# A change to a kernel

A Trainium2 kernel in Tile for eight cores. Each change is traced through the code before it is run; then its result is given, and at the end why.

## The inputs

From the reference program:

~~~python
kernel_name = 'mk_seq_postln_d2_jaxref_r8_ff1b58'
~~~

The reference program's inputs, by name, type and shape, before any split over the cores:

~~~text
L0_attn_x: bfloat16 [2, 512, 512]
L0_attn_wq: bfloat16 [512, 4096]
L0_attn_wk: bfloat16 [512, 1024]
L0_attn_wv: bfloat16 [512, 1024]
L0_attn_wo: bfloat16 [4096, 512]
L0_ffn_w1: bfloat16 [1792, 512]
L0_ffn_mean_w1: bfloat16 [1792, 512]
L0_ffn_w2: bfloat16 [512, 1792]
L0_ffn_mean_w2: bfloat16 [512, 1792]
L0_ffn_w3: bfloat16 [1792, 512]
L0_ffn_mean_w3: bfloat16 [1792, 512]
L1_attn_Wq: bfloat16 [512, 512]
L1_attn_Wk: bfloat16 [128, 512]
L1_attn_Wv: bfloat16 [128, 512]
L1_attn_Wo: bfloat16 [512, 512]
L1_ffn_Wg: bfloat16 [1376, 512]
L1_ffn_Wu: bfloat16 [1376, 512]
L1_ffn_Wd: bfloat16 [512, 1376]
L1_ffn_ag: bfloat16 [1376]
L1_ffn_au: bfloat16 [1376]
L1_ffn_ad: bfloat16 [512]
~~~

## The kernel

This version passes the check below. Parts that the changes do not touch are left out, as marked.

~~~python
import math
import ml_dtypes
import numpy as np
import concourse.bass as bass
from concourse import mybir
from concourse.kernels.custom_comms import mesh
BF = mybir.dt.bfloat16
F32 = mybir.dt.float32
I32 = mybir.dt.int32
U8 = mybir.dt.uint32
ALU = mybir.AluOpType
AF = mybir.ActivationFunctionType
AX = mybir.AxisListType
DEBUG = False
DUMPS = []
A8 = ("core_a", "core_b", "hbm")
GROUPS = [list(range(8))]
NPASS = 4
NEG = -1e30
LAG = 4
WARM0, WARM1, WARM2 = 6, 16, 10
FILL_AT = (4, 8, 11)
# ... lines 23 to 43 left out
def _normal_quantile(p):
    from statistics import NormalDist
    nd = NormalDist()
    return np.vectorize(nd.inv_cdf)(p)
# ... lines 48 to 54 left out
    mask = np.concatenate([m256, m256], 1)
# ... lines 56 to 75 left out
    def ex(a):
        a = np.broadcast_to(a[:, None, :, None], (128, 2, 3, 4))
        return a.reshape(128, 24)
    ft = [cos1, sin1, ex(z), ex(g), ex(1.0 / npre), ex(np.sqrt(npre) * 1.1), ex(n), np.broadcast_to(np.arange(1, 25)[None, :], (128, 24))]
    return bt, np.concatenate(ft, 1).astype(np.float32)
def kernel(tc, ins, outs):
    nc = tc.nc
    V, S, P, T = nc.vector, nc.scalar, nc.gpsimd, nc.tensor
# ... lines 84 to 86 left out
    def dump(name, ap, dt=F32):
        if not DEBUG:
            return
        d = nc.dram_tensor("dbg_" + name, list(ap.shape), ap.dtype)
        nc.sync.dma_start(out=d[:], in_=ap)
        DUMPS.append("dbg_" + name)
    def allgather(out_ap, in_ap):
        mesh.tile_mesh_allgather_device(tc, out_ap, in_ap, "R p f -> S p R f", replica_groups=GROUPS)
    def alltoall(out_ap, in_ap):
        mesh.tile_mesh_alltoall_device(tc, out_ap, in_ap, replica_groups=GROUPS)
    keep = tc.alloc_tile_pool(name="keep", bufs=1)
    bt = keep.tile([128, bt_np.shape[1]], BF, name="bt")
    ft = keep.tile([128, ft_np.shape[1]], F32, name="ft")
# ... lines 100 to 112 left out
    iota8 = cnt_t[:, 0:8]
    ones_f = keep.tile([128, 128], F32, name="ones_f")
    V.memset(ones_f[:], 1.0)
    cvec = keep.tile([128, 2], BF, name="cvec")
    V.memset(cvec[:, 0:1], 1.0)
    V.memset(cvec[:, 1:2], 0.5)
    mhalf = keep.tile([128, 1], F32, name="mhalf")
    V.memset(mhalf[:], -0.5)
    xres = keep.tile([128, 512], BF, name="xres")
    allB = keep.tile([128, 8, 4, 160], BF, name="allB")
    mineC = keep.tile([128, 2, 4, 172], BF, name="mineC")
    mineD = keep.tile([86, 2, 512], BF, name="mineD")
    qaT = keep.tile([128, 8, 4, 32], BF, name="qaT")
    qaM = keep.tile([128, 8, 4, 32], BF, name="qaM")
    ka = keep.tile([128, 8, 4, 32], BF, name="ka")
    vA = keep.tile([128, 8, 17], BF, name="vA")
# ... lines 129 to 133 left out
    zer = keep.tile([128, 272], BF, name="zer")
    P.memset(zer[:], 0.0)
    lnp = tc.alloc_tile_pool(name="lnp", bufs=1)
    late = []
    def layernorm(ysrc, res, nm, want_f32=True):
        s = lnp.tile([128, 512], F32, name=nm + "s", tag="lns")
        V.tensor_tensor(out=s[:], in0=ysrc, in1=res, op=ALU.add)
        st = lnp.tile([128, 6], F32, name=nm + "st", tag="lnst")
        V.bn_stats(out=st[:], in_=s[:])
        mv = lnp.tile([128, 2], F32, name=nm + "mv", tag="lnmv")
        V.bn_aggr(out=mv[:], in_=st[:])
        ve = lnp.tile([128, 1], F32, name=nm + "ve", tag="lnve")
        V.tensor_scalar(out=ve[:], in0=mv[:, 1:2], scalar1=1e-5, scalar2=None, op0=ALU.add)
        rs = lnp.tile([128, 1], F32, name=nm + "rs", tag="lnrs")
        rs_ins = P.tensor_tensor(out=rs[:], in0=ve[:], in1=mhalf[:], op=ALU.pow)
        late.append(rs_ins.ins)
        xb = lnp.tile([128, 512], BF, name=nm + "xb", tag="xb", bufs=2)
        V.tensor_scalar(out=xb[:], in0=s[:], scalar1=mv[:, 0:1], scalar2=rs[:], op0=ALU.subtract, op1=ALU.mult)
        xf = None
        if want_f32:
            xf = lnp.tile([128, 512], F32, name=nm + "xf", tag="xf", bufs=2)
            V.tensor_scalar(out=xf[:], in0=s[:], scalar1=mv[:, 0:1], scalar2=rs[:], op0=ALU.subtract, op1=ALU.mult)
        return xb, xf
    L0 = tc.alloc_tile_pool(name="l0", bufs=1)
    allA = [L0.tile([128, 8, 4, 224], BF, name=f"allA{i}") for i in range(2)]
    allW2 = L0.tile([112, 8, 2, 512], BF, name="allW2")
    L0w = tc.alloc_tile_pool(name="l0w", bufs=2)
    psA = tc.alloc_tile_pool(name="psA", bufs=6, space=bass.MemoryType.PSUM)
    psT = tc.alloc_tile_pool(name="psT", bufs=2, space=bass.MemoryType.PSUM)
    def pa(nm):
        return psA.tile([128, 512], F32, name=nm, tag="A")
    def pt(nm):
        return psT.tile([128, 1024], BF, name=nm, tag="T")
    def transpose(out, in_):
        n = in_.shape[0]
        T.transpose(out, in_, ident[:n, :n])
    wsrc = L0w.tile([128, 512], BF, name="wsrc", tag="raw")
    V.memset(wsrc[:], 0.0)
    wps = pa("warm0")
    for i in range(WARM0):
        T.matmul(wps[:], lhsT=wsrc[:, 0:128], rhs=wsrc[:], start=True, stop=True)
    last_mm = []
    def stay_warm(n, nm):
        with tc.issue_after(last_mm[-1]):
            wt = pa("warm" + nm)
            for _ in range(n):
                T.matmul(wt[:], lhsT=ident, rhs=xres[:], start=True, stop=True)
    x_in = ins["L0_attn_x"]
    x_sb = L0.tile([128, 8, 512], BF, name="x_sb", tag="xo1")
    nc.sync.dma_start(out=bt[:, 0:128], in_=bt_d[:, 0:128])
    nc.sync.dma_start(out=x_sb[:, 0:4, :], in_=x_in[0].rearrange("(j p) h -> p j h", p=128))
    wk = L0.tile([128, 4, 128], BF, name="wk")
    nc.sync.dma_start(out=wk[:], in_=ins["L0_attn_wk"][:].rearrange("(a p) n -> p a n", p=128))
    wq = L0.tile([128, 4, 512], BF, name="wq")
    nc.sync.dma_start(out=wq[:], in_=ins["L0_attn_wq"][:].rearrange("(a p) n -> p a n", p=128))
    nc.sync.dma_start(out=bt[:, 128:], in_=bt_d[:, 128:])
    wv = L0.tile([128, 4, 128], BF, name="wv")
# ... lines 191 to 193 left out
    for nm in ("w1", "w3"):
        pair = []
        for pre in ("L0_ffn_", "L0_ffn_mean_"):
            t = L0.tile([112, 2, 512], BF, name=pre + nm)
            nc.sync.dma_start(out=t[:], in_=ins[pre + nm][:].rearrange("(c p) h -> p c h", p=112))
            pair.append(t[:].rearrange("p c h -> p (c h)"))
        wraw.append(pair)
    pair = []
    for pre in ("L0_ffn_", "L0_ffn_mean_"):
        t = L0.tile([128, 4, 224], BF, name=pre + "w2")
        nc.sync.dma_start(out=t[:], in_=ins[pre + "w2"][:].rearrange("(a p) i -> p a i", p=128))
        pair.append(t[:].rearrange("p a i -> p (a i)"))
    wraw.append(pair)
    w1qkv = L0.tile([96, 512], BF, name="w1qkv")
    nc.sync.dma_start(out=w1qkv[0:64, :], in_=ins["L1_attn_Wq"][:])
    nc.sync.dma_start(out=w1qkv[64:80, :], in_=ins["L1_attn_Wk"][:])
    nc.sync.dma_start(out=w1qkv[80:96, :], in_=ins["L1_attn_Wv"][:])
    w1o = L0.tile([64, 512], BF, name="w1o")
# ... lines 212 to 214 left out
    wo = L0.tile([128, 32, 512], BF, name="wo")
    def load_wo(c):
        nc.sync.dma_start(out=wo[:, 8 * c:8 * c + 8, :],
                          in_=ins["L0_attn_wo"][1024 * c:1024 * c + 1024, :].rearrange("(a p) n -> p a n", p=128))
# ... lines 219 to 221 left out
    wd = L0.tile([128, 4, 172], BF, name="wd")
    ad = L0.tile([128, 4], BF, name="ad")
    nc.sync.dma_start(out=ft[:], in_=ft_d[:])
    def load_l1():
        for wn, an in (("L1_ffn_Wg", "L1_ffn_ag"), ("L1_ffn_Wu", "L1_ffn_au")):
            t = L0.tile([86, 2, 512], BF, name=wn)
            V.tensor_copy(out=t[0:1, 0, 0:1], in_=mineB[0:1, 0, 0:1])
            nc.sync.dma_start(out=t[:], in_=ins[wn][:].rearrange("(c p) h -> p c h", p=86))
            a = L0.tile([86, 2], BF, name=an)
            nc.sync.dma_start(out=a[:], in_=ins[an][:].rearrange("(c p) -> p c", p=86))
            gu.append((t, a))
        nc.sync.dma_start(out=wd[:], in_=ins["L1_ffn_Wd"][:].rearrange("(a p) i -> p a i", p=128))
        nc.sync.dma_start(out=ad[:], in_=ins["L1_ffn_ad"][:].rearrange("(a p) -> p a", p=128))
    xT = L0.tile([128, 4, 1024], BF, name="xT")
    def x_transpose(b):
        for kp in range(2):
# ... lines 238 to 244 left out
            if kp == 0:
                S.copy(out=dst, in_=src)
            else:
                V.tensor_copy(out=dst, in_=src)
    qT = [[L0.tile([128, 512], BF, name=f"qT{h}{b}") for b in range(2)] for h in range(4)]
    kT = [L0.tile([128, 512], BF, name=f"kT{b}") for b in range(2)]
    vS = [L0.tile([128, 4, 128], BF, name=f"vS{b}") for b in range(2)]
    def proj_rope(w_ap, b, dst, nm, eng=P):
        acc = pa("qa" + nm)
        for kc in range(4):
            T.matmul(acc[:], lhsT=w_ap[:, kc, :], rhs=xT[:, kc, 512 * b:512 * b + 512], start=kc == 0, stop=kc == 3)
        raw = L0w.tile([128, 512], BF, name="raw" + nm, tag="raw")
        S.copy(out=raw[:], in_=acc[:])
        t1 = L0w.tile([128, 512], BF, name="t1" + nm, tag="t1")
        eng.tensor_tensor(out=t1[:], in0=raw[:], in1=cos0, op=ALU.mult)
        t2 = L0w.tile([128, 512], BF, name="t2" + nm, tag="t2")
        V.tensor_tensor(out=t2[0:64, :], in0=raw[64:128, :], in1=sin0[64:128, :], op=ALU.mult)
        V.tensor_tensor(out=t2[64:128, :], in0=raw[0:64, :], in1=sin0[0:64, :], op=ALU.mult)
        V.tensor_tensor(out=dst, in0=t1[:], in1=t2[:], op=ALU.add)
    def proj_k(b):
        proj_rope(wk[:], b, kT[b][:], f"k{b}")
    def proj_q(b, h):
        proj_rope(wq[:, :, 128 * h:128 * h + 128], b, qT[h][b][:], f"q{b}{h}", V if h >= 2 else P)
    def proj_v(b):
        acc = pa(f"v{b}")
        for j in range(4):
            for kc in range(4):
                T.matmul(acc[:, 128 * j:128 * j + 128], lhsT=xT[:, kc, (4 * b + j) * 128:(4 * b + j) * 128 + 128],
                         rhs=wv[:, kc, :], start=kc == 0, stop=kc == 3)
        S.copy(out=vS[b][:], in_=acc[:].rearrange("p (j d) -> p j d", j=4))
    oT = [L0.tile([128, 8, 256], BF, name=f"oT{i}") for i in range(2)]
    sm = 128.0 ** -0.5
    def unit_a(u):
        hp, blk = u // 8, u % 8
        b, j = blk // 4, blk % 4
        w0 = 128 if j == 0 else 0
        W = 256 - w0
        k0 = max(j - 1, 0) * 128
        pP = L0w.tile([128, 2, 256], BF, name=f"pP{u}", tag="pP", bufs=4)
        st = L0w.tile([128, 8], F32, name=f"st{u}", tag="st", bufs=5)
        s = pa(f"s{u}")
        s2 = s[:].rearrange("p (h k) -> p h k", h=2)[:, :, w0:256]
        m2 = mask0.rearrange("p (h k) -> p h k", h=2)[:, :, w0:256]
        T.matmul(s2, lhsT=ident, rhs=m2, start=True, stop=False)
        for hh in range(2):
            T.matmul(s2[:, hh, :], lhsT=qT[2 * hp + hh][b][:, j * 128:j * 128 + 128],
                     rhs=kT[b][:, k0:k0 + W], start=False, stop=hh == 1)
        V.reduce_max(out=st[:, 0:2], in_=s2, axis=AX.X)
        V.tensor_scalar(out=st[:, 2:4], in0=st[:, 0:2], scalar1=-sm, scalar2=None, op0=ALU.mult)
        for hh in range(2):
            S.activation(out=pP[:, hh, 0:W], in_=s2[:, hh, :], func=AF.Exp, scale=sm,
                         bias=st[:, 2 + hh:3 + hh], accum_out=st[:, 4 + hh:5 + hh])
        return pP, st
    def unit_b(u, ctx):
        pP, st = ctx
        hp, blk = u // 8, u % 8
        b, j = blk // 4, blk % 4
        W = 128 if j == 0 else 256
        kb0 = max(j - 1, 0)
        V.reciprocal(out=st[:, 6:8], in_=st[:, 4:6])
        dg = L0w.tile([128, 2, 128], BF, name=f"dg{u}", tag="dg", bufs=3)
# ... lines 306 to 308 left out
        t = psT.tile([128, 512], F32, name=f"pt{u}", tag="T")
        for hh in range(2):
            for kb in range(nkb):
                i = kb * 2 + hh
                T.matmul(t[:, i * 128:i * 128 + 128], lhsT=pP[:, hh, kb * 128:kb * 128 + 128], rhs=dg[:, hh, :], start=True, stop=True)
        pTs = L0w.tile([128, 2, 256], BF, name=f"pTs{u}", tag="pTs", bufs=3)
        S.copy(out=pTs[:, 0:nkb, :], in_=t[:, 0:nkb * 256].rearrange("p (k t) -> p k t", k=nkb))
        return pTs
    def unit_c(u, pTs):
        hp, blk = u // 8, u % 8
        b, j = blk // 4, blk % 4
        nkb = 1 if j == 0 else 2
        kb0 = max(j - 1, 0)
        oacc = pa(f"o{u}")
        for kb in range(nkb):
            mm = T.matmul(oacc[:, 0:256], lhsT=vS[b][:, kb0 + kb, :], rhs=pTs[:, kb, :], start=kb == 0, stop=kb == nkb - 1)
        last_mm.append(mm.ins)
        V.tensor_copy(out=oT[hp][:, blk, :], in_=oacc[:, 0:256])
    part = keep.tile([128, 4], F32, name="part")
    V.memset(part[:], 0.0)
    def prep_diff(i):
        w, m = wraw[i]
        P.tensor_tensor(out=w, in0=w, in1=m, op=ALU.subtract)
    def prep_abs(i):
        w, m = wraw[i]
        np_, nf = w.shape
        junk = L0w.tile([128, 1024], BF, name=f"junk{i}", tag="junk", bufs=1)
        S.activation(out=junk[:np_, :nf], in_=w, func=AF.Abs, accum_out=part[:np_, i:i + 1])
    def prep_sign(i):
        S.activation(out=wraw[i][0], in_=wraw[i][0], func=AF.Sign)
    coef = keep.tile([128, 4], F32, name="coef")
    parts = keep.tile([128, 8, 4], F32, name="parts")
    def gather_coef():
        allgather(parts[:], part[:])
    def prep_coef():
        psum_ = keep.tile([128, 4], F32, name="psum_")
        V.reduce_sum(out=psum_[:], in_=parts[:].rearrange("p r f -> p f r"), axis=AX.X)
        cp = pa("cps")
        T.matmul(cp[:, 0:4], lhsT=ones_f[:], rhs=psum_[:], start=True, stop=True)
        V.tensor_scalar(out=coef[:], in0=cp[:, 0:4], scalar1=1.0 / (1792 * 512), scalar2=None, op0=ALU.mult)
    mineA = [L0.tile([128, 4, 224], BF, name=f"mineA{i}") for i in range(2)]
    def prep_a(i):
        w, m = wraw[i]
        wb = w.rearrange("p (c h) -> p c h", c=2)
        V.scalar_tensor_tensor(out=w, in0=w, scalar=coef[:112, i:i + 1], in1=m, op0=ALU.mult, op1=ALU.add)
        t = pt(f"wbt{i}")
        tv = t[:, 0:896].rearrange("p (k c) -> p k c", k=4)
        for c in range(2):
            for kc in range(4):
                transpose(tv[:, kc, c * 112:c * 112 + 112], wb[:, c, kc * 128:kc * 128 + 128])
        S.copy(out=mineA[i][:], in_=tv)
        allgather(allA[i][:].rearrange("p r k c -> p r (k c)"), mineA[i][:].rearrange("p k c -> p (k c)"))
    mineW2 = L0.tile([112, 2, 512], BF, name="mineW2")
    def prep_w2():
        w, m = wraw[2]
        w2b = w.rearrange("p (a i) -> p a i", a=4)
        V.scalar_tensor_tensor(out=w, in0=w, scalar=coef[:, 2:3], in1=m, op0=ALU.mult, op1=ALU.add)
        t = pt("w2bt")
        tv = t[:112, :].rearrange("p (c h) -> p c h", c=2)
        for c in range(2):
            for a in range(4):
                transpose(tv[:, c, a * 128:a * 128 + 128], w2b[:, a, c * 112:c * 112 + 112])
        S.copy(out=mineW2[:], in_=tv)
    mineB = L0.tile([128, 4, 160], BF, name="mineB")
    def prep_b():
        t = pt("wB")
        tv = t[:, 0:640].rearrange("p (k c) -> p k c", k=4)
        for kc in range(4):
            transpose(tv[:, kc, 0:96], w1qkv[:, kc * 128:kc * 128 + 128])
            transpose(tv[:, kc, 96:160], w1o[:, kc * 128:kc * 128 + 128])
        V.tensor_copy(out=mineB[:], in_=tv)
    def scale_c(i):
        w, a = gu[i]
        af = L0.tile([86, 2], F32, name=f"af{i}")
        P.tensor_copy(out=af[:], in_=a[:])
        for c in range(2):
            P.tensor_scalar(out=w[:, c, :], in0=w[:, c, :], scalar1=af[:, c:c + 1], scalar2=None, op0=ALU.mult)
    def prep_c(i):
        w, a = gu[i]
        t = pt(f"wC{i}")
        tv = t[:, 0:688].rearrange("p (k c) -> p k c", k=4)
        for c in range(2):
            for kc in range(4):
                transpose(tv[:, kc, c * 86:c * 86 + 86], w[:, c, kc * 128:kc * 128 + 128])
        S.copy(out=mineC[:, i], in_=tv)
    def scale_d():
        adf = L0.tile([128, 4], F32, name="adf")
        P.tensor_copy(out=adf[:], in_=ad[:])
        for a in range(4):
            P.tensor_scalar(out=wd[:, a, :], in0=wd[:, a, :], scalar1=adf[:, a:a + 1], scalar2=None, op0=ALU.mult)
    def prep_d():
        t = pt("wD")
        tv = t[:86, :].rearrange("p (c h) -> p c h", c=2)
        for c in range(2):
            for a in range(4):
                transpose(tv[:, c, a * 128:a * 128 + 128], wd[:, a, c * 86:c * 86 + 86])
        V.tensor_copy(out=mineD[:], in_=tv)
# ... lines 406 to 410 left out
    fillers = {
        0: [lambda: x_transpose(1), lambda: proj_k(1)],
        1: [lambda: prep_diff(0), lambda: proj_q(1, 0), lambda: prep_abs(0), lambda: proj_q(1, 1)],
        2: [lambda: prep_diff(1), lambda: proj_v(1), lambda: prep_abs(1), lambda: prep_diff(2)],
        3: [lambda: prep_abs(2), gather_coef, lambda: proj_q(0, 2)],
        4: [lambda: proj_q(0, 3), lambda: prep_sign(0)],
        5: [lambda: proj_q(1, 2), lambda: prep_sign(1), prep_coef],
        6: [lambda: prep_a(0), lambda: proj_q(1, 3)],
        7: [lambda: prep_a(1), lambda: prep_sign(2)],
        9: [prep_w2],
        11: [prep_b],
        13: [load_l1],
    }
    oR = L0.tile([128, 2, 8, 256], BF, name="oR", tag="xo1")
    ctxs = {}
    pts = {}
    DEPTH = 3
    y = None
    def out_proj(hp, R):
        for hh in range(2):
            mm = T.matmul(y[:], lhsT=oR[:, hp, R, 128 * hh:128 * hh + 128], rhs=wo[:, 4 * R + 2 * hp + hh, :],
                     start=hp == 0 and R == 0 and hh == 0, stop=hp == 1 and R == 7 and hh == 1)
            last_mm.append(mm.ins)
    for u in range(DEPTH):
        ctxs[u] = unit_a(u)
# ... lines 436 to 450 left out
    L0w = tc.alloc_tile_pool(name="l0f", bufs=1)
# ... lines 452 to 460 left out
    def rowT(xb, nm, pool):
        t = pt("xt" + nm)
        for kc in range(4):
            transpose(t[:, kc * 128:kc * 128 + 128], xb[:, kc * 128:kc * 128 + 128])
        xt = pool.tile([128, 4, 128], BF, name="xt" + nm, tag="xt")
        V.tensor_copy(out=xt[:], in_=t[:, 0:512].rearrange("p (k t) -> p k t", k=4))
        return xt
    def ffn(xt, GU, DN, pc, nm, pool):
        hT = pool.tile([128, 16, 128], BF, name="hT" + nm, tag="hT")
        for g4 in range(4):
            pg = []
            for i in range(2):
                acc = pa(f"f{nm}{g4}{i}")
                for c4 in range(4):
                    R, c = (g4 * 4 + c4) // 2, (g4 * 4 + c4) % 2
                    for kc in range(4):
                        T.matmul(acc[:pc, c4 * 128:c4 * 128 + 128], lhsT=GU(i)[:, R, kc, c * pc:c * pc + pc],
                                 rhs=xt[:, kc, :], start=kc == 0, stop=kc == 3)
                pg.append(acc)
            th = pool.tile([128, 512], BF, name=f"th{nm}{g4}", tag="th")
            S.activation(out=th[:pc, :], in_=pg[0][:pc, :], func=AF.Tanh, scale=0.5)
            a = pool.tile([128, 512], F32, name=f"a{nm}{g4}", tag="ffa")
            V.scalar_tensor_tensor(out=a[:pc, :], in0=th[:pc, :], scalar=1.0, in1=pg[0][:pc, :], op0=ALU.add, op1=ALU.mult)
            V.scalar_tensor_tensor(out=hT[:pc, 4 * g4:4 * g4 + 4, :].rearrange("p c t -> p (c t)"), in0=a[:pc, :],
                                   scalar=0.5, in1=pg[1][:pc, :], op0=ALU.mult, op1=ALU.mult)
        yy = pa("y" + nm)
        for ch in range(16):
            mm = T.matmul(yy[:], lhsT=hT[:pc, ch, :], rhs=DN[:, ch // 2, ch % 2, :], start=ch == 0, stop=ch == 15)
            last_mm.append(mm.ins)
        return yy
    xt1 = rowT(x1b, "1", L0w)
    y = ffn(xt1, lambda i: allA[i], allW2, 112, "f0", L0w)
    stay_warm(12, "c")
    x2b, x2f = layernorm(y[:], x1f[:], "x2")
# ... lines 495 to 501 left out
    qkvs = L1s.tile([128, 8, 96], BF, name="qkvs")
    for half in range(2):
        acc = pa(f"qkv{half}")
        av = acc[:, 0:384].rearrange("p (r c) -> p r c", r=4)
        for kc in range(4):
            mm = T.matmul(av, lhsT=xt2[:, kc, :], rhs=allB[:, 4 * half:4 * half + 4, kc, 0:96], start=kc == 0, stop=kc == 3)
            last_mm.append(mm.ins)
        if half == 0:
            S.copy(out=qkvs[:, 0:4, :], in_=av)
        else:
            V.tensor_copy(out=qkvs[:, 4:8, :], in_=av)
    qkv = L1s.tile([128, 8, 96], BF, name="qkv")
# ... lines 514 to 523 left out
    L1 = tc.alloc_tile_pool(name="l1", bufs=1)
    L1w = tc.alloc_tile_pool(name="l1w", bufs=2)
    L1m = tc.alloc_tile_pool(name="l1m", bufs=14)
    psD = tc.alloc_tile_pool(name="psD", bufs=1, space=bass.MemoryType.PSUM)
    psC = tc.alloc_tile_pool(name="psC", bufs=2, space=bass.MemoryType.PSUM)
    def pD(nm, tag="A"):
        return psD.tile([128, 512], F32, name=nm, tag=tag, bufs=4 if tag == "A" else 2)
    def pC(nm):
        return psC.tile([128, 512], F32, name=nm, tag="C")
    allC = L1.tile([128, 8, 2, 4, 172], BF, name="allC")
    allD = L1.tile([86, 8, 2, 512], BF, name="allD")
    X = qkv[:, :, 0:80].rearrange("p r (h d) -> p r h d", h=5)
    cb = cos1.unsqueeze(2).to_broadcast([128, 8, 5, 16])
    sb_lo = sin1[:, :, 0:8].unsqueeze(2).to_broadcast([128, 8, 5, 8])
    sb_hi = sin1[:, :, 8:16].unsqueeze(2).to_broadcast([128, 8, 5, 8])
    r1 = L1.tile([128, 8, 5, 16], F32, name="r1")
    r2 = L1.tile([128, 8, 5, 16], F32, name="r2")
    V.tensor_tensor(out=r1[:], in0=X, in1=cb, op=ALU.mult)
    P.tensor_tensor(out=r2[:, :, :, 0:8], in0=X[:, :, :, 8:16], in1=sb_lo, op=ALU.mult)
    V.tensor_tensor(out=r2[:, :, :, 8:16], in0=X[:, :, :, 0:8], in1=sb_hi, op=ALU.mult)
    V.tensor_tensor(out=qaM[:, :, :, 0:16], in0=r1[:, :, 0:4, :], in1=r2[:, :, 0:4, :], op=ALU.add)
    V.tensor_tensor(out=ka[:, :, :, 0:16], in0=r1[:, :, 4:5, :].to_broadcast([128, 8, 4, 16]),
                    in1=r2[:, :, 4:5, :].to_broadcast([128, 8, 4, 16]), op=ALU.add)
    P.tensor_copy(out=qaT[:, :, :, 0:16], in_=qaM[:, :, :, 0:16])
    P.tensor_copy(out=vA[:, :, 0:16], in_=qkv[:, :, 80:96])
    vH = L1.tile([128, 8, 17], BF, name="vH")
    P.tensor_scalar(out=vH[:], in0=vA[:], scalar1=0.5, scalar2=None, op0=ALU.mult)
    def tr_blocks(src, blks, nm, dst, eng):
        t = psD.tile([128, 1024], BF, name=nm, tag="A", bufs=4)
        n = len(blks)
        for i, bl in enumerate(blks):
            T.transpose(t[:, i * 128:i * 128 + 128], src[:, bl].rearrange("p h d -> p (h d)"), ident)
        if eng is S:
            S.copy(out=dst, in_=t[:, 0:n * 128])
        else:
            V.tensor_copy(out=dst, in_=t[:, 0:n * 128])
    kT1 = L1.tile([128, 1024], BF, name="kT1")
    qT0 = L1.tile([128, 1024], BF, name="qT0")
    tr_blocks(qaM, range(8), "tq", qT0[:], V)
    gps = pC("gps")
    gv = gps[:, 0:102].rearrange("p (g d) -> p g d", g=6)
    for b in range(2):
# ... lines 566 to 570 left out
    gs = L1.tile([128, 6, 17], BF, name="gs")
    V.tensor_copy(out=gs[:], in_=gv)
    us = L1.tile([128, 6, 4, 17], F32, name="us")
    for h in range(4):
        u = pD(f"u{h}")
        for bj in range(6):
            blk = (bj // 3) * 4 + bj % 3 + 1
            T.matmul(u[:, 17 * bj:17 * bj + 17], lhsT=qT0[32 * h:32 * h + 32, blk * 128:blk * 128 + 128],
                     rhs=gs[32 * h:32 * h + 32, bj, :], start=True, stop=True, tile_position=(32 * h, 0))
        uv = u[:, 0:102].rearrange("p (g d) -> p g d", g=6)
        if h % 2 == 0:
            V.tensor_copy(out=us[:, :, h, :], in_=uv)
        else:
            S.copy(out=us[:, :, h, :], in_=uv)
    warm = psC.tile([128, 512], F32, name="warm1", tag="C")
    for i in range(WARM1):
        T.matmul(warm[:], lhsT=ident, rhs=qT0[:, 0:512], start=True, stop=True)
    pr = L1.tile([128, 6, 4, 16], F32, name="pr")
    for b in range(2):
        V.tensor_tensor(out=pr[:, 3 * b:3 * b + 3], in0=us[:, 3 * b:3 * b + 3, :, 0:16],
                        in1=qaM[:, 4 * b + 1:4 * b + 4, :, 0:16], op=ALU.mult)
    st1 = L1.tile([128, 10, 24], F32, name="st1")
    m2, mean, var, tmp, sd, y0, gg, bd = [st1[:, i, :] for i in range(8)]
    V.reduce_sum(out=m2, in_=pr[:].rearrange("p g h d -> p (g h) d"), axis=AX.X)
    V.scalar_tensor_tensor(out=mean, in0=us[:, :, :, 16].rearrange("p g h -> p (g h)"), scalar=-1.0, in1=invn_t,
                           op0=ALU.mult, op1=ALU.mult)
    V.tensor_tensor(out=var, in0=m2, in1=invn_t, op=ALU.mult)
    V.tensor_tensor(out=tmp, in0=mean, in1=mean, op=ALU.mult)
    V.tensor_tensor(out=var, in0=var, in1=tmp, op=ALU.subtract)
    V.tensor_scalar(out=var, in0=var, scalar1=1e-20, scalar2=None, op0=ALU.max)
    yi = L1.tile([128, 24], I32, name="yi")
    V.tensor_scalar(out=yi[:], in0=var.bitcast(I32), scalar1=1, scalar2=None, op0=ALU.logical_shift_right)
    V.tensor_scalar(out=yi[:], in0=yi[:], scalar1=-1.0, scalar2=1597463007.0, op0=ALU.mult, op1=ALU.add)
    V.tensor_tensor(out=sd, in0=var, in1=yi[:].bitcast(F32), op=ALU.mult)
    W4 = [L1.tile([128, 4, 12], F32, name=f"W4{b}") for b in range(2)]
    V4 = [[L1.tile([128, 4, 12], F32, name=f"V4{b}{k}") for k in range(2)] for b in range(2)]
    G4 = [L1.tile([128, 4, 12], F32, name=f"G4{b}") for b in range(2)]
    dd = [L1.tile([128, 12], F32, name=f"dd{b}") for b in range(2)]
    N4 = [L1.tile([128, 4, 12], F32, name=f"N4{b}") for b in range(2)]
    V.tensor_tensor(out=tmp, in0=sd, in1=z_t, op=ALU.mult)
    qTt = [L1.tile([128, 384], BF, name=f"qTt{b}") for b in range(2)]
    def bc2(ap):
        return ap.unsqueeze(1).to_broadcast([128, 2, 12])
    def set_t(b, x_ap, y_ap, eng, k):
        v4 = V4[b][k][:].rearrange("p (a s) c -> p a s c", s=2)
        hi = qaT[:, 4 * b + 1:4 * b + 4, :, 16]
        lo = qaT[:, 4 * b + 1:4 * b + 4, :, 17]
        x3 = x_ap.rearrange("p (j h) -> p j h", j=3)
        y3 = y_ap.rearrange("p (j h) -> p j h", j=3)
        eng.tensor_tensor(out=hi, in0=x3, in1=y3, op=ALU.add)
        eng.tensor_tensor(out=v4[:, :, 0, :], in0=bc2(x_ap), in1=bc2(y_ap), op=ALU.add)
        eng.tensor_tensor(out=lo, in0=V4[b][k][:, 0, :].rearrange("p (j h) -> p j h", j=3), in1=hi, op=ALU.subtract)
    for b in range(2):
        c12 = slice(12 * b, 12 * b + 12)
        set_t(b, tmp[:, c12], mean[:, c12], V, 0)
    V.tensor_tensor(out=gg, in0=sd, in1=g_t, op=ALU.mult)
    V.scalar_tensor_tensor(out=bd, in0=mean, scalar=-1.0, in1=mean, op0=ALU.mult, op1=ALU.max)
    V.tensor_tensor(out=bd, in0=bd, in1=sd, op=ALU.add)
    V.tensor_tensor(out=bd, in0=bd, in1=bnd_t, op=ALU.mult)
    for b in range(2):
        c12 = slice(12 * b, 12 * b + 12)
        P.tensor_copy(out=W4[b][:, 0, :], in_=bd[:, c12])
        P.tensor_copy(out=W4[b][:, 1, :], in_=nrow_t[:, c12])
        P.tensor_scalar(out=W4[b][:, 2, :], in0=bd[:, c12], scalar1=-1.0, scalar2=None, op0=ALU.mult)
        P.memset(W4[b][:, 3, :], 0.0)
    one_c, half_c = cvec[:, 0:1], cvec[:, 1:2]
    def kblk(b, h, kb):
        return kT1[32 * h:32 * h + 32, (4 * b + kb) * 128:(4 * b + kb) * 128 + 128]
    PARTS = (((0, 0, 1, 4), ), ((0, 1, 2, 4), (256, 2, 3, 4)), ((0, 1, 1, 2), (128, 2, 2, 3), (256, 3, 3, 4)))
    def tile_blocks(ti):
        return [(off + 128 * (j - j0), kb, j) for kb_, (off, kb, j0, j1) in enumerate(PARTS[ti]) for j in range(j0, j1)]
    def scores(D, ti, b, h, rows, r0, diag, late=False):
        for off, kb, j0, j1 in PARTS[ti]:
            if r0 == 0 and ti == 0:
                j0 = 0
            T.matmul(D[:, off:off + (j1 - j0) * 128], lhsT=kblk(b, h, kb),
                     rhs=rows[32 * h:32 * h + 32, (j0 - r0) * 128:(j1 - r0) * 128],
                     start=True, stop=not diag, tile_position=(32 * h, 0))
            if diag and not late:
                T.matmul(D[:, off:off + 128], lhsT=ident, rhs=maskT, start=False, stop=True)
    def threshold_rows(b, nm):
        tr_blocks(qaT, range(4 * b + 1, 4 * b + 4), nm, qTt[b][:], S)
    TILES = [(0, 0), (0, 1), (2, 2), (0, 3), (1, 0), (2, 1), (0, 2), (1, 3), (2, 0), (1, 1), (1, 2), (2, 3)]
    def score_group(ti, b, heads, tag, nm):
        ts = [pD(f"D{nm}{ti}{h}", tag) for h in heads]
        for off, kb, j0, j1 in PARTS[ti]:
            for h, D in zip(heads, ts):
                T.matmul(D[:, off:off + (j1 - j0) * 128], lhsT=kblk(b, h, kb),
                         rhs=qTt[b][32 * h:32 * h + 32, (j0 - 1) * 128:(j1 - 1) * 128],
                         start=True, stop=True, tile_position=(32 * h, 0))
        return ts
    tri3 = triT.unsqueeze(1).to_broadcast([128, 3, 128])
    def on_act(ti, h):
        return ti < 2
    def update(b, ps, cnt):
        w4, v4, g4, n4 = W4[b], V4[b][ps % 2], G4[b], N4[b]
        c2 = bc2(cnt[:, 0:12])
        V.tensor_copy(out=v4[:].rearrange("p (a s) c -> p a s c", s=2)[:, :, 1, :], in_=c2)
        V.tensor_scalar(out=g4[:, 1:3, :], in0=c2, scalar1=128.5, scalar2=None, op0=ALU.is_ge)
        V.tensor_scalar(out=g4[:, 0:4:3, :], in0=c2, scalar1=128.5, scalar2=None, op0=ALU.is_lt)
        def bracket():
            P.tensor_tensor(out=n4[:], in0=v4[:], in1=w4[:], op=ALU.subtract)
            P.tensor_tensor(out=n4[:], in0=n4[:], in1=g4[:], op=ALU.mult)
            P.tensor_tensor(out=w4[:], in0=w4[:], in1=n4[:], op=ALU.add)
        if ps == 0:
            d_ = dd[b][:]
            P.tensor_scalar(out=d_, in0=v4[:, 1, :], scalar1=-124.0, scalar2=None, op0=ALU.add)
            P.tensor_tensor(out=d_, in0=d_, in1=gg[:, 12 * b:12 * b + 12], op=ALU.mult)
            set_t(b, v4[:, 0, :], d_, P, 1)
            bracket()
            return
        bracket()
        if ps == NPASS - 1:
            put_t(b, w4[:, 0, :], P)
            return
        P.tensor_tensor(out=n4[:, 0:2, :], in0=w4[:, 0:2, :], in1=w4[:, 2:4, :], op=ALU.subtract)
        P.tensor_scalar(out=n4[:, 2, :], in0=w4[:, 1, :], scalar1=-123.5, scalar2=None, op0=ALU.add)
    def update2(b, ps):
        w4, n4 = W4[b], N4[b]
        if ps in (0, NPASS - 1):
            return
        f_, rd = n4[:, 2, :], n4[:, 3, :]
        V.reciprocal(out=rd, in_=n4[:, 1, :])
        P.tensor_tensor(out=f_, in0=f_, in1=rd, op=ALU.mult)
        P.tensor_scalar(out=f_, in0=f_, scalar1=0.98, scalar2=None, op0=ALU.min)
        P.tensor_tensor(out=f_, in0=f_, in1=n4[:, 0, :], op=ALU.mult)
        set_t(b, f_, w4[:, 2, :], P, (ps + 1) % 2)
    def put_t(b, t_ap, eng):
        hi = qaT[:, 4 * b + 1:4 * b + 4, :, 16]
        lo = qaT[:, 4 * b + 1:4 * b + 4, :, 17]
        t3 = t_ap.rearrange("p (j h) -> p j h", j=3)
        eng.tensor_copy(out=hi, in_=t3)
        eng.tensor_tensor(out=lo, in0=t3, in1=hi, op=ALU.subtract)
    Y8 = [L1.tile([128, 12, 8], F32, name=f"Y8{b}") for b in range(2)]
    rot = []
    def below_pair(b, j, heads, nm, Rs, masked):
        N = (j + 1) * 128
        tag = "AAB"[len(rot) % 3]
        rot.append(nm)
        As = [pD(f"{nm}{b}{j}{h}", tag) for h in heads]
        for h, A in zip(heads, As):
            T.matmul(A[:, 0:N], lhsT=qTt[b][32 * h:32 * h + 32, (j - 1) * 128:j * 128],
                     rhs=kT1[32 * h:32 * h + 32, 512 * b:512 * b + N], start=True, stop=not masked, tile_position=(32 * h, 0))
        for i, A in enumerate(As):
            if masked:
                T.matmul(A[:, N - 128:N], lhsT=ident, rhs=mask0[:, 128:256], start=False, stop=not Rs)
            if Rs:
                T.matmul(A[:, 0:N], lhsT=negI, rhs=Rs[i][:, 0:N], start=False, stop=True)
        return As
    def below_relu(b, j, heads, direct):
        N = (j + 1) * 128
        Rs = []
        As = below_pair(b, j, heads, "A", [], direct)
        for h, A in zip(heads, As):
            R = L1m.tile([128, 512], BF, name=f"R{b}{j}{h}", tag="R", bufs=6)
            S.activation(out=R[:, 0:N], in_=A[:, 0:N], func=AF.Relu, scale=1e8)
            Rs.append(R)
        return As, Rs
    def below_max(b, j, heads, direct, As, Rs):
        N = (j + 1) * 128
        if direct:
            ys = []
            for h, A, R in zip(heads, As, Rs):
                y = L1m.tile([128, 512], F32, name=f"y{b}{j}{h}", tag="y", bufs=3)
                V.scalar_tensor_tensor(out=y[:, 0:N], in0=R[:, 0:N], scalar=-1.0, in1=A[:, 0:N], op0=ALU.mult, op1=ALU.add)
                ys.append(y)
        else:
            ys = below_pair(b, j, heads, "B", Rs, True)
        for h, y in zip(heads, ys):
            V.max(out=Y8[b][:, (j - 1) * 4 + h, :], in_=y[:, 0:N])
    def select(b):
        w4 = W4[b]
        sel = L1.tile([128, 3, 96], F32, name=f"sel{b}")
        d, e, y = [sel[:, i, :].rearrange("p (c k) -> p c k", k=8) for i in range(3)]
        sm_ = L1.tile([128, 3, 12], F32, name=f"sm{b}")
        vd = L1.tile([128, 12], U8, name=f"vd{b}")
        rr, sum_, thr = [sm_[:, i, :] for i in range(3)]
        V.tensor_scalar(out=rr, in0=w4[:, 3, :], scalar1=-1.0, scalar2=128.0, op0=ALU.mult, op1=ALU.add)
        V.tensor_tensor(out=d, in0=iota8.unsqueeze(1).to_broadcast([128, 12, 8]),
                        in1=rr.unsqueeze(2).to_broadcast([128, 12, 8]), op=ALU.subtract)
        V.tensor_scalar(out=vd[:], in0=rr, scalar1=7.5, scalar2=None, op0=ALU.is_lt)
        V.scalar_tensor_tensor(out=e, in0=d, scalar=-1.0, in1=d, op0=ALU.add, op1=ALU.mult)
        V.tensor_scalar(out=e, in0=e, scalar1=0.0, scalar2=0.5, op0=ALU.is_equal, op1=ALU.mult)
        V.tensor_tensor(out=y, in0=e, in1=Y8[b][:], op=ALU.mult)
        V.reduce_sum(out=sum_, in_=y, axis=AX.X)
        V.tensor_tensor(out=thr, in0=sum_, in1=w4[:, 0, :], op=ALU.add)
        V.copy_predicated(out=w4[:, 2, :], mask=vd[:], data=thr)
        put_t(b, w4[:, 2, :], V)
    mx = L1.tile([128, 8, 4], F32, name="mx")
    qTm = [L1.tile([128, 512], BF, name=f"qTm{b}") for b in range(2)]
    def row_max(blk, h0):
        b, j = blk // 4, blk % 4
        N = (j + 1) * 128
        es = []
        for h in (h0, h0 + 1):
            e = pD(f"rs{blk}{h}", "B")
            T.matmul(e[:, 0:N], lhsT=qT0[32 * h:32 * h + 32, blk * 128:blk * 128 + 128],
                     rhs=kT1[32 * h:32 * h + 32, 512 * b:512 * b + N], start=True, stop=False, tile_position=(32 * h, 0))
            es.append(e)
        for e in es:
            T.matmul(e[:, N - 128:N], lhsT=ident, rhs=mask0[:, 128:256], start=False, stop=True)
        for i, e in enumerate(es):
            V.reduce_max(out=mx[:, blk, h0 + i:h0 + i + 1], in_=e[:, 0:N], axis=AX.X)
    def max_rows(b):
        c4 = slice(4 * b, 4 * b + 4)
        P.tensor_copy(out=qaM[:, c4, :, 16], in_=mx[:, c4])
        P.tensor_tensor(out=qaM[:, c4, :, 17], in0=mx[:, c4], in1=qaM[:, c4, :, 16], op=ALU.subtract)
        tr_blocks(qaM, range(4 * b, 4 * b + 4), f"tm{b}", qTm[b][:], S)
    ee = {}
    def exps(b, h0, ti):
        n = 512 if ti == 0 else 384
        es = [pD(f"e{b}{h}{ti}") for h in (h0, h0 + 1)]
        for i, e in enumerate(es):
            if ti != 2:
                scores(e, ti, b, h0 + i, qTm[b], 0, ti == 0, late=True)
        if ti == 0:
            for e in es:
                T.matmul(e[:, 0:128], lhsT=ident, rhs=maskT, start=False, stop=True)
        if ti == 2:
            for e in es:
                T.matmul(e[:, 0:384], lhsT=ident, rhs=maskT.unsqueeze(1).to_broadcast([128, 3, 128]), start=True, stop=False)
            for off, kb, j0, j1 in PARTS[2]:
                for i, e in enumerate(es):
                    h = h0 + i
                    T.matmul(e[:, off:off + 128], lhsT=kblk(b, h, kb), rhs=qTm[b][32 * h:32 * h + 32, j0 * 128:j1 * 128],
                             start=False, stop=kb == 3, tile_position=(32 * h, 0))
        for i, e in enumerate(es):
            t = L1.tile([128, n], BF, name=f"ee{b}{h0 + i}{ti}")
            S.activation(out=t[:], in_=e[:, 0:n], func=AF.Exp, scale=0.25)
            ee[b, h0 + i, ti] = t
    def rm_fills(b):
        f = [lambda x=x, h=h: row_max(x, h) for x in range(4 * b, 4 * b + 4) for h in (0, 2)]
        return f + [lambda: max_rows(b)]
    def exp_fills(b):
        return [lambda h=h, k=k: exps(b, h, k) for k in range(3) for h in (0, 2)]
    rms = rm_fills(0) + rm_fills(1)
    exs = []
    half = {}
    def run_rm(n):
        for _ in range(n):
            if rms:
                rms.pop(0)()
                if len(rms) == 9:
                    exs.extend(exp_fills(0))
                if len(rms) == 0:
                    exs.extend(exp_fills(1))
    def run_ex(n):
        for _ in range(n):
            if exs:
                exs.pop(0)()
    def thresholds(i):
        b = i % 2
        C = pC(f"C{i}")
        half[i] = C
        t = C[:, 256:448].bitcast(BF)
        for n in range(3):
            T.transpose(t[:, n * 128:n * 128 + 128], qaT[:, 4 * b + 1 + n].rearrange("p h d -> p (h d)"), ident)
        S.copy(out=qTt[b][:], in_=t)
    def count_tile(i, ti, h, mk, last=False):
        cnt = half[i]
        blocks = tile_blocks(ti)
        for n, (off, kb, j) in enumerate(blocks):
            col = (j - 1) * 4 + h
            T.matmul(cnt[:, col:col + 1], lhsT=mk[:, off:off + 128], rhs=half_c if on_act(ti, h) else one_c,
                     start=False, stop=last and n == len(blocks) - 1)
    def act_masks(i, ti, heads):
        b = i % 2
        mks = []
        for h, D in zip(heads, score_group(ti, b, heads, "A", f"{i}")):
            mk = L1m.tile([128, 384], BF, name=f"mk{i}{ti}{h}", tag="mk")
            S.activation(out=mk[:], in_=D[:, 0:384], func=AF.Sign)
            mks.append((h, mk))
        return mks
    def dve_masks(i, heads):
        b = i % 2
        mks = []
        for h, D in zip(heads, score_group(2, b, heads, "B", f"{i}")):
            mk = L1m.tile([128, 384], BF, name=f"mk{i}2{h}", tag="mk")
            V.scalar_tensor_tensor(out=mk[:].rearrange("p (j q) -> p j q", j=3),
                                   in0=D[:, 0:384].rearrange("p (j q) -> p j q", j=3), scalar=0.0, in1=tri3,
                                   op0=ALU.is_ge, op1=ALU.mult)
            mks.append((h, mk))
        return mks
    def finish(i, mks):
        for n, (h, mk) in enumerate(mks):
            count_tile(i, 1, h, mk, n == len(mks) - 1)
        update(i % 2, i // 2, half[i])
    ET = mybir.EngineType
    stream = tc.manual_schedule(engines={ET.PE, ET.DVE, ET.Activation})
    stream.__enter__()
    thresholds(0)
    thresholds(1)
    NH = 2 * NPASS
    for i in range(NH):
        m0 = act_masks(i, 0, (0, 1, 2, 3))
        m2 = dve_masks(i, (0, 1))
        T.matmul(half[i][:, 0:12], lhsT=ident, rhs=kadd_b, start=True, stop=False)
        for h, mk in m0[:2]:
            count_tile(i, 0, h, mk)
        m1 = act_masks(i, 1, (0, 1))
        m2 += dve_masks(i, (2, ))
        m2 += dve_masks(i, (3, ))
        for h, mk in m0[2:]:
            count_tile(i, 0, h, mk)
        m1 += act_masks(i, 1, (2, 3))
        for h, mk in m2[:2]:
            count_tile(i, 2, h, mk)
        for h, mk in m1[:2]:
            count_tile(i, 1, h, mk)
        run_rm(1)
        if i:
            thresholds(i + 1)
        for h, mk in m2[2:]:
            count_tile(i, 2, h, mk)
        finish(i, m1[2:])
        run_ex(1)
        run_rm(1)
        update2(i % 2, i // 2)
    thresholds(NH + 1)
    pend = []
    n = 0
    for b in range(2):
        for j in (3, 2, 1):
            for heads in ((0, 1), (2, 3)):
                pend.append((b, j, heads, n % 2 == 1, *below_relu(b, j, heads, n % 2 == 1)))
                if len(pend) > 1:
                    below_max(*pend.pop(0))
                run_rm(1)
                run_ex(1)
                if n == 6:
                    select(0)
                n += 1
    while pend:
        below_max(*pend.pop(0))
    select(1)
    run_rm(20)
    run_ex(20)
    stream.__exit__(None, None, None)
    if DEBUG:
        dump("w40", W4[0][:])
        dump("w41", W4[1][:])
        dump("st1", st1[:, 0:4, :])
    allgather(allC[:].rearrange("p r i k c -> p r (i k c)"), mineC[:].rearrange("p i k c -> p (i k c)"))
    allgather(allD[:].rearrange("p r c h -> p r (c h)"), mineD[:].rearrange("p c h -> p (c h)"))
    osend = L1.tile([128, 8, 64], BF, name="osend")
    for b in range(2):
        threshold_rows(b, f"tf{b}")
        oacc = pC(f"oacc{b}")
        T.matmul(oacc[:, 0:272], lhsT=ident, rhs=zer[:], start=True, stop=False)
        ov = oacc[:, 0:272].rearrange("p (j h d) -> p j h d", j=4, h=4)
        def av(lhsT, j, h, kb, half, last=False):
            T.matmul(ov[:, j, h, :], lhsT=lhsT, rhs=vH[:, 4 * b + kb, :] if half else vA[:, 4 * b + kb, :],
                     start=False, stop=last)
        for h in range(4):
            av(ee[b, h, 0][:, 0:128], 0, h, 0, False)
            for ti in range(3):
                if on_act(ti, h):
                    o = 128 if ti == 0 else 0
                    for off, kb, j in tile_blocks(ti):
                        av(ee[b, h, ti][:, o + off:o + off + 128], j, h, kb, True)
        pend = []
        def flush(last):
            ti, h, p = pend.pop(0)
            blocks = tile_blocks(ti)
            for i, (off, kb, j) in enumerate(blocks):
                av(p[:, off:off + 128], j, h, kb, on_act(ti, h), last and i == len(blocks) - 1)
        for ti, h in TILES:
            D = pD(f"DF{b}{ti}{h}", "A" if on_act(ti, h) else "B")
            scores(D, ti, b, h, qTt[b], 1, False)
            o = 128 if ti == 0 else 0
            E = ee[b, h, ti][:, o:o + 384]
            if on_act(ti, h):
                mk = L1m.tile([128, 384], BF, name=f"fm{b}{ti}{h}", tag="mk")
                S.activation(out=mk[:], in_=D[:, 0:384], func=AF.Sign)
                V.tensor_tensor(out=mk[:], in0=mk[:], in1=E, op=ALU.mult)
                p = mk
            else:
                V.scalar_tensor_tensor(out=E, in0=D[:, 0:384], scalar=0.0, in1=E, op0=ALU.is_ge, op1=ALU.mult)
                p = E
            pend.append((ti, h, p))
            if len(pend) > 4:
                flush(False)
        while pend:
            flush(len(pend) == 1)
        rl = L1w.tile([128, 4, 4], F32, name=f"rl1{b}", tag="rl1")
        V.reciprocal(out=rl[:], in_=ov[:, :, :, 16])
        V.tensor_tensor(out=osend[:, 4 * b:4 * b + 4, :].rearrange("p j (h d) -> p j h d", h=4), in0=ov[:, :, :, 0:16],
                        in1=rl[:].unsqueeze(3).to_broadcast([128, 4, 4, 16]), op=ALU.mult)
    orc = L1.tile([128, 8, 64], BF, name="orc")
    alltoall(orc[:], osend[:])
    psC.release()
    psD.release()
    psA = tc.alloc_tile_pool(name="psA2", bufs=5, space=bass.MemoryType.PSUM)
    psT = tc.alloc_tile_pool(name="psT2", bufs=3, space=bass.MemoryType.PSUM)
    ot = rowT(orc[:].rearrange("p r c -> p (r c)"), "o", L1w)
    y = pa("y1")
    for kc in range(4):
        mm = T.matmul(y[:], lhsT=ot[:, kc, :], rhs=allB[:, :, kc, 96:160], start=kc == 0, stop=kc == 3)
        last_mm.append(mm.ins)
    stay_warm(9, "e")
    x3b, x3f = layernorm(y[:], x2f[:], "x3")
    dump("x3", x3f[:])
    xt3 = rowT(x3b, "3", L1w)
    y = ffn(xt3, lambda i: allC[:, :, i], allD, 86, "f1", L1w)
    x4b, _ = layernorm(y[:], x3f[:], "x4", want_f32=False)
    fin = L1.tile([128, 8, 512], BF, name="fin")
# ... lines 977 to 986 left out
~~~

## The check

Each version is built for the chip and then run in the instruction-level simulator with its race detector on. The run must end, and the outputs must be finite and agree with the reference within bounds. A version can fail by a data race, a semaphore race, a deadlock, NaN or inf, wrong values, a read of memory that it has not written, or a refusal by the build. The simulator fills memory that was never written with NaN and refuses most reads of bytes that still belong to an earlier tile. Tile gives a tile its slot at its first write; tiles of one tag take their slots in the order in which the code first writes them, while other ready work may be reordered; a deadlock over slots is found when the kernel is built.

## Change 1, to the kernel above

~~~diff
--- before.py
+++ after.py
@@ -738,24 +738,24 @@
             ys = below_pair(b, j, heads, "B", Rs, True)
         for h, y in zip(heads, ys):
             V.max(out=Y8[b][:, (j - 1) * 4 + h, :], in_=y[:, 0:N])
-    def select(b):
+    def select(b, eng):
         w4 = W4[b]
         sel = L1.tile([128, 3, 96], F32, name=f"sel{b}")
         d, e, y = [sel[:, i, :].rearrange("p (c k) -> p c k", k=8) for i in range(3)]
         sm_ = L1.tile([128, 3, 12], F32, name=f"sm{b}")
         vd = L1.tile([128, 12], U8, name=f"vd{b}")
         rr, sum_, thr = [sm_[:, i, :] for i in range(3)]
-        V.tensor_scalar(out=rr, in0=w4[:, 3, :], scalar1=-1.0, scalar2=128.0, op0=ALU.mult, op1=ALU.add)
-        V.tensor_tensor(out=d, in0=iota8.unsqueeze(1).to_broadcast([128, 12, 8]),
+        eng.tensor_scalar(out=rr, in0=w4[:, 3, :], scalar1=-1.0, scalar2=128.0, op0=ALU.mult, op1=ALU.add)
+        eng.tensor_tensor(out=d, in0=iota8.unsqueeze(1).to_broadcast([128, 12, 8]),
                         in1=rr.unsqueeze(2).to_broadcast([128, 12, 8]), op=ALU.subtract)
-        V.tensor_scalar(out=vd[:], in0=rr, scalar1=7.5, scalar2=None, op0=ALU.is_lt)
-        V.scalar_tensor_tensor(out=e, in0=d, scalar=-1.0, in1=d, op0=ALU.add, op1=ALU.mult)
-        V.tensor_scalar(out=e, in0=e, scalar1=0.0, scalar2=0.5, op0=ALU.is_equal, op1=ALU.mult)
-        V.tensor_tensor(out=y, in0=e, in1=Y8[b][:], op=ALU.mult)
-        V.reduce_sum(out=sum_, in_=y, axis=AX.X)
-        V.tensor_tensor(out=thr, in0=sum_, in1=w4[:, 0, :], op=ALU.add)
-        V.copy_predicated(out=w4[:, 2, :], mask=vd[:], data=thr)
-        put_t(b, w4[:, 2, :], V)
+        eng.tensor_scalar(out=vd[:], in0=rr, scalar1=7.5, scalar2=None, op0=ALU.is_lt)
+        eng.scalar_tensor_tensor(out=e, in0=d, scalar=-1.0, in1=d, op0=ALU.add, op1=ALU.mult)
+        eng.tensor_scalar(out=e, in0=e, scalar1=0.0, scalar2=0.5, op0=ALU.is_equal, op1=ALU.mult)
+        eng.tensor_tensor(out=y, in0=e, in1=Y8[b][:], op=ALU.mult)
+        eng.reduce_sum(out=sum_, in_=y, axis=AX.X)
+        eng.tensor_tensor(out=thr, in0=sum_, in1=w4[:, 0, :], op=ALU.add)
+        eng.copy_predicated(out=w4[:, 2, :], mask=vd[:], data=thr)
+        put_t(b, w4[:, 2, :], eng)
     mx = L1.tile([128, 8, 4], F32, name="mx")
     qTm = [L1.tile([128, 512], BF, name=f"qTm{b}") for b in range(2)]
     def row_max(blk, h0):
@@ -771,15 +771,17 @@
             T.matmul(e[:, N - 128:N], lhsT=ident, rhs=mask0[:, 128:256], start=False, stop=True)
         for i, e in enumerate(es):
             V.reduce_max(out=mx[:, blk, h0 + i:h0 + i + 1], in_=e[:, 0:N], axis=AX.X)
-    def max_rows(b):
+    def max_rows_split(b):
         c4 = slice(4 * b, 4 * b + 4)
         P.tensor_copy(out=qaM[:, c4, :, 16], in_=mx[:, c4])
         P.tensor_tensor(out=qaM[:, c4, :, 17], in0=mx[:, c4], in1=qaM[:, c4, :, 16], op=ALU.subtract)
+    def max_rows(b):
         tr_blocks(qaM, range(4 * b, 4 * b + 4), f"tm{b}", qTm[b][:], S)
     ee = {}
+    spare = []
     def exps(b, h0, ti):
         n = 512 if ti == 0 else 384
-        es = [pD(f"e{b}{h}{ti}") for h in (h0, h0 + 1)]
+        es = [pC(f"e{b}{h}{ti}") if spare else pD(f"e{b}{h}{ti}") for h in (h0, h0 + 1)]
         for i, e in enumerate(es):
             if ti != 2:
                 scores(e, ti, b, h0 + i, qTm[b], 0, ti == 0, late=True)
@@ -800,6 +802,7 @@
             ee[b, h0 + i, ti] = t
     def rm_fills(b):
         f = [lambda x=x, h=h: row_max(x, h) for x in range(4 * b, 4 * b + 4) for h in (0, 2)]
+        f[-1] = lambda: (row_max(4 * b + 3, 2), max_rows_split(b))
         return f + [lambda: max_rows(b)]
     def exp_fills(b):
         return [lambda h=h, k=k: exps(b, h, k) for k in range(3) for h in (0, 2)]
@@ -861,8 +864,9 @@
     thresholds(0)
     thresholds(1)
     NH = 2 * NPASS
+    RM = (3, 3, 3, 3, 2, 2, 2, 2)
+    m0 = act_masks(0, 0, (0, 1, 2, 3))
     for i in range(NH):
-        m0 = act_masks(i, 0, (0, 1, 2, 3))
         m2 = dve_masks(i, (0, 1))
         T.matmul(half[i][:, 0:12], lhsT=ident, rhs=kadd_b, start=True, stop=False)
         for h, mk in m0[:2]:
@@ -877,16 +881,19 @@
             count_tile(i, 2, h, mk)
         for h, mk in m1[:2]:
             count_tile(i, 1, h, mk)
-        run_rm(1)
         if i:
             thresholds(i + 1)
+        run_ex(1)
         for h, mk in m2[2:]:
             count_tile(i, 2, h, mk)
+        run_rm(1)
         finish(i, m1[2:])
-        run_ex(1)
-        run_rm(1)
+        if i < NH - 1:
+            m0 = act_masks(i + 1, 0, (0, 1, 2, 3))
+        run_rm(RM[i] - 1)
         update2(i % 2, i // 2)
     thresholds(NH + 1)
+    spare.append(True)
     pend = []
     n = 0
     for b in range(2):
@@ -898,11 +905,11 @@
                 run_rm(1)
                 run_ex(1)
                 if n == 6:
-                    select(0)
+                    select(0, P)
                 n += 1
     while pend:
         below_max(*pend.pop(0))
-    select(1)
+    select(1, V)
     run_rm(20)
     run_ex(20)
     stream.__exit__(None, None, None)
~~~

### Trace

1. The diff, in order.
- `select(b, eng)`: ten calls move from a fixed `V` to `eng`. They touch `sel`, `sm_`, `vd`, `W4[b]`, `Y8[b]` and `qaT`.
- `max_rows` is split: the two `P` writes of `qaM[..., 16:18]` become `max_rows_split`, and the transposes stay in `max_rows`.
- `spare`: once it is non-empty, `exps` takes its PSUM tiles from `pC` (tag C, 2 banks) instead of `pD` tag A (4 banks).
- `f[-1]` in `rm_fills` runs the last `row_max` and then the split.
- Main loop: `RM`; `m0` is computed one iteration ahead; `run_ex` and `run_rm` change place. Touched: tags A, B, C and `mk`.
- Tail: `spare.append(True)`, `select(0, P)`, `select(1, V)`.

2. Prefetched `m0`: does it read a stale `qTt`? `act_masks(i + 1, 0, ...)` reads `qTt[(i+1)%2]`, which `thresholds(i+1)` writes. For i=0, `thresholds(1)` ran before the loop. For i=1, `if i: thresholds(i + 1)` writes `qTt[0]` before the prefetch of `act_masks(2, ...)`. For i=6, `thresholds(7)` precedes the prefetch for 7. At i=7 the guard `i < NH - 1` stops it. `thresholds(2)` at i=1 reads `qaT` for b=0, finished by `set_t` in `update(0,0,...)` at i=0; `thresholds(3)` at i=2 follows `update` of i=1; `thresholds(4)` at i=3 follows `update2(0, 1)` at i=2. No stale version is read.

3. `mk` slots (`L1m`, 14). One iteration writes 4 for m0, then 2, 2, 1, 1 and 2: twelve. The prefetch takes slots 12, 13, 0 and 1. Slots 0 and 1 held `m0[:2]`, counted early in iteration i. In iteration 1, `m2` takes 2 and 3, which held `m0[2:]` of iteration 0, also counted. The Sign that rewrites a slot follows PE work already earlier in PE's order, so no cycle forms here.

4. PSUM tag A, 4 banks. The prefetch writes four D tiles after `finish(i, ...)`. The four banks were last held by `m1` tiles or an `exps` pair; their Sign or Exp reads come earlier in the Activation order. In the following `run_rm(RM[i] - 1)`, a `max_rows` transposes into tag A; it waits for the prefetched Signs, issued already. `row_max` uses tag B (2 banks), whose previous readers are `dve_masks` and `reduce_max`, earlier in DVE order. The next `act_masks(i, 1, (0, 1))` again follows these readers. That is free of a wait cycle.

5. PSUM tag C, 2 banks. C0 and C1 fill both. C2 at i=1 replaces C0, whose last read is `update` at i=0. At i=7, C8 replaces C6; after the loop C9 replaces C7, read by `finish(7, ...)`. C8 and C9 are read last by `S.copy(out=qTt[b][:], in_=t)`. With `spare` set, an `exps` pair takes these banks, each released by its Exp. The later pairs do the same, and `oacc` follows them. `psC` is released only after the tail. Both `pC` and `pD` give [128, 512] F32, one bank each, so the `e[:, 0:n]` indices hold with n of 512 or 384.

6. Filler counts. `rms` has 9 + 9 = 18 entries. The loop asks 4×3 + 4×2 = 20, so it empties at i=6. After i=2 nine are gone, `len(rms) == 9` holds, and `exp_fills(0)` enters. `run_ex(1)` at i=3 to 7 takes 5 of the 12; the twelve tail steps take the other 7. The pops are one at a time, so neither length test is skipped. All `ee` entries exist before the AV stage.

7. The split. `max_rows_split(b)` runs after `row_max(4 * b + 3, 2)`, the last writer of `mx[:, c4]`. The next pop transposes `qaM`, which Tile orders after the `P` writes. The lambda's `b` is the function argument, so late binding does no harm. For b=0 the pops are the 8th and 9th, both at i=2, placed around `finish(2, ...)`.

8. Can the free Pool order close a cycle? The manual schedule covers PE, DVE and Activation. `max_rows_split` waits on a DVE `reduce_max` that precedes `update2`'s `V.reciprocal`; if Pool takes it before the bracket ops, DVE still reaches the reduces first. In `select(0, P)`, Pool waits only on DVE results already written in order (`Y8[0]`, done by the pop at n=6). The Y8 entries for j=3, 2, 1 number six pairs, popped at n=1 through 6. No DVE instruction inside the stream waits on select(0)'s results.

9. Is each op of `select(0, P)` legal on GpSimd? All operands are in SBUF, so the PSUM ban does not bite: `iota8`, `w4`, `sel`, `sm_`, `Y8`, `vd`, and `qaT` in `put_t`. Op by op:
- `eng.tensor_scalar` and `eng.tensor_tensor`: other lines issue both on `P`, broadcast inputs included (`sb_lo`), though no `tensor_scalar` there has two ops or a comparison.
- `eng.scalar_tensor_tensor(out=e, ...)`: every printed use elsewhere is on `V`.
- `eng.reduce_sum(out=sum_, in_=y, axis=AX.X)`: a reduction along the free axis. The Trainium skill's GPSIMD page directs free-axis reduction to VectorE's `tensor_reduce` and names only partition-axis reduction for GpSimd.
- `eng.copy_predicated(out=w4[:, 2, :], ...)`: the VectorE page lists `CopyPredicated` and `scalar_tensor_tensor` among Vector instructions; the GPSIMD page's common memory operations are `memset` and `tensor_copy`.

10. Does the kernel itself show the limits of `P`? In `update2`, `P.tensor_scalar(out=f_, ..., scalar1=0.98, op0=ALU.min)` followed by `P.tensor_tensor(out=f_, in0=f_, in1=n4[:, 0, :], op=ALU.mult)` is exactly one `scalar_tensor_tensor` with min and mult, yet it is written as two. `V.reciprocal(out=rd, ...)` interrupts the same Pool chain to go to DVE. In `ffn` and elsewhere the three-input form is always on `V`. This fits an engine without those forms. It is not proof: the Trainium skill does not say that the builder refuses any of the three. Three unproven forms stand in one call, and any one refused stops the build.

11. If all three build, do the values hold? `rr` and `d` are small integers in fp32; `vd` receives 0 or 1 as uint32, as before. `put_t(b, ..., P)` is already used in `update`. Pool instructions are chained on the same partitions, so no core reads another core's partitions, and Tile supplies the waits. `threshold_rows(0, ...)` reads `qaT` after these writes through tracked dependences. Values then match.

12. Weighing. The schedule changes close: the riskiest, the prefetch, closes at `if i: thresholds(i + 1)` standing before it, and `spare` closes at the `S.copy` reads of C8 and C9. What remains open is `select(0, P)`, with `scalar_tensor_tensor`, `reduce_sum` along X and `copy_predicated` issued on GpSimd for the first time. A build refusal there would come before anything runs. The forecast is a refusal by the build, with moderate confidence, and otherwise a pass.

Verdict before the run: the build refuses it (chance of passing: 36 in 100).

### Result

The version was refused by the build.

~~~text
ValueError: I-2777: Engine Pool is invalid for TensorScalarPtr instruction. Must be DVE. A scalar_tensor_tensor runs only on the Vector engine (DVE), and the compiler refuses the program. Use nc.vector.scalar_tensor_tensor
~~~

## Trying a fix

Step 9 lists this form: with `select(0, P)`, the `eng.scalar_tensor_tensor(out=e, ...)` line is the TensorScalarPtr that I-2777 allows only on DVE. The repair must keep `select` on Pool using forms it takes, also for step 9's other unproven forms, `reduce_sum` and `copy_predicated`.

~~~diff
--- before.py
+++ after.py
@@ -744,5 +744,5 @@
         d, e, y = [sel[:, i, :].rearrange("p (c k) -> p c k", k=8) for i in range(3)]
         sm_ = L1.tile([128, 3, 12], F32, name=f"sm{b}")
-        vd = L1.tile([128, 12], U8, name=f"vd{b}")
+        vd = L1.tile([128, 12], F32, name=f"vd{b}")
         rr, sum_, thr = [sm_[:, i, :] for i in range(3)]
         eng.tensor_scalar(out=rr, in0=w4[:, 3, :], scalar1=-1.0, scalar2=128.0, op0=ALU.mult, op1=ALU.add)
@@ -750,10 +750,16 @@
                         in1=rr.unsqueeze(2).to_broadcast([128, 12, 8]), op=ALU.subtract)
         eng.tensor_scalar(out=vd[:], in0=rr, scalar1=7.5, scalar2=None, op0=ALU.is_lt)
-        eng.scalar_tensor_tensor(out=e, in0=d, scalar=-1.0, in1=d, op0=ALU.add, op1=ALU.mult)
+        eng.tensor_scalar(out=e, in0=d, scalar1=-1.0, scalar2=None, op0=ALU.add)
+        eng.tensor_tensor(out=e, in0=e, in1=d, op=ALU.mult)
         eng.tensor_scalar(out=e, in0=e, scalar1=0.0, scalar2=0.5, op0=ALU.is_equal, op1=ALU.mult)
         eng.tensor_tensor(out=y, in0=e, in1=Y8[b][:], op=ALU.mult)
-        eng.reduce_sum(out=sum_, in_=y, axis=AX.X)
+        eng.tensor_tensor(out=y[:, :, 0:4], in0=y[:, :, 0:4], in1=y[:, :, 4:8], op=ALU.add)
+        eng.tensor_tensor(out=y[:, :, 0:2], in0=y[:, :, 0:2], in1=y[:, :, 2:4], op=ALU.add)
+        eng.tensor_tensor(out=sum_, in0=y[:, :, 0], in1=y[:, :, 1], op=ALU.add)
         eng.tensor_tensor(out=thr, in0=sum_, in1=w4[:, 0, :], op=ALU.add)
-        eng.copy_predicated(out=w4[:, 2, :], mask=vd[:], data=thr)
+        eng.tensor_tensor(out=thr, in0=thr, in1=vd[:], op=ALU.mult)
+        eng.tensor_scalar(out=vd[:], in0=vd[:], scalar1=-1.0, scalar2=1.0, op0=ALU.mult, op1=ALU.add)
+        eng.tensor_tensor(out=vd[:], in0=vd[:], in1=w4[:, 2, :], op=ALU.mult)
+        eng.tensor_tensor(out=w4[:, 2, :], in0=thr, in1=vd[:], op=ALU.add)
         put_t(b, w4[:, 2, :], eng)
     mx = L1.tile([128, 8, 4], F32, name="mx")
~~~

Only `tensor_scalar` and `tensor_tensor` remain in `select`. At most two of the eight terms in `y` are nonzero, so the pairwise sum keeps its value; a mask of 0 or 1 selects exactly while `thr` is finite. `vd` keeps its 48 bytes. Open risks are the comparisons `is_lt` and `is_equal` on Pool, a nonfinite unused `thr`, and a schedule fault that the refusal hid. These weigh less than the cured refusal. Chance of passing: 77 in 100.

The patched version passed the check.

The run confirms that the refusal is gone and that the build accepts every op left in `select(0, P)`. It was not run on a chip. The patch cures the fault, adds no ordering beyond what its data need, and keeps `select(0, P)` on Pool; it gives up the fused, reduce and predicated forms, also in `select(1, V)`. That the last two had to go is not proven. Beside the `tensor_scalar` and `tensor_tensor` on its own lines, `select` calls `put_t`, which also issues `eng.tensor_copy`.

## Why change 1 failed

The rule that decides the case is the build's, stated in its message: the fused op with one scalar and two tensor inputs belongs to the Vector engine alone. Before the change, `select` named `V` on each of its lines, so no call could send that op elsewhere. The message reports only this op; whether `reduce_sum` or `copy_predicated` would have been refused on Pool was not run.

On a chip. The build refuses this version, so no program exists and nothing reaches a chip.

The trace in hindsight. The forecast was right. Steps 9 and 10 decided it: they named `scalar_tensor_tensor` on `P`, and noted that `update2` writes a min and a mult on Pool as two ops. They treated the refusal as unproven; the message settles it for this op, not for the other two, and the patched version uses neither of those.

Step 7 is false in "placed around `finish(2, ...)`": at i=2 the `run_rm(1)` before `finish` makes the 7th pop, and the 8th and 9th both come from `run_rm(RM[i] - 1)`, after `finish` and the prefetch. The order of the split before the transposes is not affected, and the verdict does not rest on it.

Step 8 is false in "Pool waits only on DVE results": the writes of `qaT` in `put_t` must also wait for the PE transposes in `thresholds(8)`, which read those bytes. Those transposes stand earlier in PE's order, so no cycle follows.

To carry over. When a helper's engine becomes a parameter, check every op in its body against each engine passed; a `scalar_tensor_tensor` sent to Pool is refused by the build.
